# A change to a kernel

A Trainium2 kernel in Tile for eight cores. Each change is traced through the code before it is run; then its result is given, and at the end why.

## The inputs

From the reference program:

~~~python
kernel_name = 'mk_flamingo_gated_d2_seqx_r8_3d45a7'
~~~

The reference program's inputs, by name, type and shape, before any split over the cores:

~~~text
x: bfloat16 [8, 128, 512]
ctx_4096: bfloat16 [8, 128, 512]
mask_1x1xSxS2_ff0: bfloat16 [1, 1, 128, 128]
g_xattn: bfloat16 [2]
g_ffn: bfloat16 [2]
L0_ffn_W_base: bfloat16 [512, 512]
L0_ffn_b_base: bfloat16 [512]
L0_ffn_W_gate: bfloat16 [8, 512]
L0_ffn_A: bfloat16 [8, 16, 512]
L0_ffn_B: bfloat16 [8, 512, 16]
L1_xattn_Wq: bfloat16 [4096, 512]
L1_xattn_Wk: bfloat16 [1024, 512]
L1_xattn_Wv: bfloat16 [1024, 512]
L1_xattn_Wo: bfloat16 [512, 4096]
L1_xattn_q_norm_w: bfloat16 [128]
L1_xattn_k_norm_w: bfloat16 [128]
L1_ffn_lora_A: bfloat16 [8, 16, 512]
L1_ffn_lora_B: bfloat16 [8, 512, 16]
L1_ffn_W: bfloat16 [512, 512]
L1_ffn_bias: bfloat16 [512]
L1_ffn_lora_weights: bfloat16 [8]
~~~

## The kernel

This version passes the check below. Lines that stand in the diff are not repeated here, as marked.

~~~python
import numpy as np
import ml_dtypes
from concourse import mybir
BF = mybir.dt.bfloat16
F32 = mybir.dt.float32
ALU = mybir.AluOpType
ACT = mybir.ActivationFunctionType
AX = mybir.AxisListType
EPS = 1e-5
C8 = ("core_a", "core_b", "hbm")
RG = [list(range(8))]
def input_shard_spec():
    return {
        "x": (C8, None, None),
        "ctx_4096": (C8, None, None),
        "L0_ffn_W_base": (C8, None),
        "L0_ffn_W_gate": (C8, None),
        "L0_ffn_A": (C8, None, None),
        "L0_ffn_B": (None, C8, None),
        "L1_xattn_Wq": (C8, None),
        "L1_xattn_Wk": (C8, None),
        "L1_xattn_Wv": (C8, None),
        "L1_xattn_Wo": (None, C8),
        "L1_ffn_lora_B": (None, C8, None),
        "L1_ffn_W": (C8, None),
    }
def dft_tables():
    L, M = 128, 256
    t, s = np.arange(L), np.arange(M)
    T = {k: np.zeros((L, L)) for k in ("F1", "Fs", "C1", "C2", "VE1", "VE2", "VO1", "VO2", "WO", "IE1", "IE2", "IO1", "IO2")}
    ext = np.zeros((M, L))
    ext[s, np.minimum(s, L - 1)] = 1
    re = lambda f: np.cos(2 * np.pi * f * t / L)
    im = lambda f: -np.sin(2 * np.pi * f * t / L)
    rem = lambda f: np.cos(2 * np.pi * f * s / M) @ ext
    imm = lambda f: -np.sin(2 * np.pi * f * s / M) @ ext
    for k in range(64):
        fe, fo = 2 * k, 2 * k + 1
        z = 0.0 if k == 0 else 1.0
        w = 1.0 if k == 0 else 2.0
        T["F1"][:, k] = re(k)
        T["F1"][:, 64 + k] = re(64) if k == 0 else im(k)
        T["Fs"][:, k] = z * im(k)
        T["Fs"][:, 64 + k] = z * re(k)
        c, sn = np.cos(2 * np.pi * k * t / L), np.sin(2 * np.pi * k * t / L)
        T["C1"][k] = w / L * c
        T["C1"][64 + k] = np.cos(np.pi * t) / L if k == 0 else w / L * c
        T["C2"][k] = z * w / L * sn
        T["C2"][64 + k] = -z * w / L * sn
        T["VE1"][:, k] = rem(fe)
        T["VE1"][:, 64 + k] = rem(128) if k == 0 else imm(fe)
        T["VE2"][:, k] = z * imm(fe)
        T["VE2"][:, 64 + k] = z * rem(fe)
        T["VO1"][:, k] = rem(fo)
        T["VO1"][:, 64 + k] = imm(fo)
        T["VO2"][:, k] = imm(fo)
        T["VO2"][:, 64 + k] = rem(fo)
        T["WO"][:, k] = np.cos(2 * np.pi * fo * t / M)
        T["WO"][:, 64 + k] = -np.sin(2 * np.pi * fo * t / M)
        c, sn = np.cos(2 * np.pi * fe * t / M), np.sin(2 * np.pi * fe * t / M)
        T["IE1"][k] = w / M * c
        T["IE1"][64 + k] = np.cos(np.pi * t) / M if k == 0 else w / M * c
        T["IE2"][k] = -z * w / M * sn
        T["IE2"][64 + k] = z * w / M * sn
        c, sn = np.cos(2 * np.pi * fo * t / M), np.sin(2 * np.pi * fo * t / M)
        T["IO1"][k] = T["IO1"][64 + k] = 2 / M * c
# ... lines 67 to 72 stand in the diff
    T = dft_tables()
    table = np.concatenate([T[k] for k in ORDER], axis=1).astype(ml_dtypes.bfloat16)
    cdram = nc.inline_tensor(np.ascontiguousarray(table), name="cst_tables")
    out = outs[0]
    import contextlib
    es = contextlib.ExitStack()
    with es:
        sb = es.enter_context(tc.sbuf_pool(name="sb", bufs=1))
        wk = es.enter_context(tc.sbuf_pool(name="wk", bufs=2))
        ps = es.enter_context(tc.psum_pool(name="ps", bufs=1))
        def mm_tile(shape, dtype=F32, tag="bg", bufs=2):
            return ps.tile(shape, dtype, tag=tag, bufs=bufs, name=tag)
        ctxT_all = sb.tile([128, 8, 512], BF, name="ctxT_all")
        f0_all = sb.tile([128, 8, 388], BF, name="f0_all")
        f1_all = sb.tile([128, 8, 256], BF, name="f1_all")
        wq_all = [sb.tile([128, 8, 512], BF, name=f"wq_all{i}") for i in range(4)]
        wo_all = [sb.tile([128, 8, 512], BF, name=f"wo_all{i}") for i in range(4)]
        kT_all = sb.tile([128, 8, 128], BF, name="kT_all")
        v_all = sb.tile([128, 8, 128], BF, name="v_all")
        out_all = sb.tile([128, 8, 512], BF, name="out_all")
        shared = [ctxT_all, f0_all, f1_all, *wq_all, *wo_all, kT_all, v_all, out_all]
        cc = es.enter_context(tc.collective(replica_groups=RG, shared_outs=[s[:] for s in shared], sems=len(shared)))
        sems = {id(s): m for s, m in zip(shared, cc.sems)}
        def gather(dst, src):
            inc = cc.remote_dma_broadcast_einops(dst[:], src, remote_sem=sems[id(dst)], repeat="R p f -> S p R f")
            cc.wait_inc(sems[id(dst)], inc, acquire=[dst[:]])
        def a2a(dst, src):
            inc = cc.remote_dma_broadcast_einops(dst[:], src, remote_sem=sems[id(dst)], rearrange="R p S f -> S p R f")
            cc.wait_inc(sems[id(dst)], inc, acquire=[dst[:]])
        es.enter_context(tc.manual_schedule(engines={mybir.EngineType.PE, mybir.EngineType.DVE, mybir.EngineType.Activation, mybir.EngineType.Pool}))
        nc.scalar.preload_act_table_set("natural_log_exp_and_others")
        late = []
        I = {k: v[:] for k, v in ins.items()}
        def bcast(name):
            v = I[name].unsqueeze(0)
            return v.broadcast_to([128, v.shape[1]])
        def load(shape, name, src, eng, is_late=False):
            t = sb.tile(shape, BF, name=name)
            d = eng.dma_start(out=t[:], in_=src)
            if is_late:
                late.append((is_late, d))
            return t
        x = load([128, 512], "x", I["x"][0], nc.sync)
        ctx = load([128, 512], "ctx", I["ctx_4096"][0], nc.scalar)
        cst = sb.tile([128, len(ORDER), 128], BF, name="cst")
        cflat = cst[:].rearrange("p a b -> p (a b)")
        nc.sync.dma_start(out=cflat[:, 0:512], in_=cdram[:, 0:512])
        K = {k: cst[:, i, :] for i, k in enumerate(ORDER)}
        idt = sb.tile([128, 128], BF, name="idt")
        nc.gpsimd.memset(idt[:], 1.0)
        nc.gpsimd.affine_select(idt[:], idt[:], [[-1, 128]], ALU.is_equal, 0.0, base=0, channel_multiplier=1)
        ident = idt[:]
        epst = sb.tile([128, 1], F32, name="epst")
        nc.vector.memset(epst[:], EPS)
        onest = sb.tile([128, 128], BF, name="onest")
        nc.vector.memset(onest[:], 1.0)
        K["ones"] = onest[:]
        g4 = sb.tile([128, 4], BF, name="g4")
        nc.gpsimd.dma_start(out=g4[:, 0:2], in_=bcast("g_xattn"))
        nc.gpsimd.dma_start(out=g4[:, 2:4], in_=bcast("g_ffn"))
        f0r = sb.tile([81, 512], BF, name="f0r")
        nc.sync.dma_start(out=f0r[0:64, :], in_=I["L0_ffn_W_base"])
        nc.sync.dma_start(out=f0r[64:80, :], in_=I["L0_ffn_A"][0])
        nc.scalar.dma_start(out=f0r[80:81, :], in_=I["L0_ffn_W_gate"])
        b0 = load([64, 8, 16], "b0", I["L0_ffn_B"].rearrange("e o r -> o e r"), nc.scalar)
        nc.sync.dma_start(out=cflat[:, 512:], in_=cdram[:, 512:])
        wkr = load([128, 512], "wkr", I["L1_xattn_Wk"], nc.sync)
        wvr = load([128, 512], "wvr", I["L1_xattn_Wv"], nc.sync)
        qkn = sb.tile([128, 2], BF, name="qkn")
        nc.gpsimd.dma_start(out=qkn[:, 0:1], in_=I["L1_xattn_q_norm_w"].unsqueeze(1))
        nc.gpsimd.dma_start(out=qkn[:, 1:2], in_=I["L1_xattn_k_norm_w"].unsqueeze(1))
        wq = load([128, 4, 512], "wq", I["L1_xattn_Wq"].rearrange("(h p) d -> p h d", p=128), nc.sync, True)
        wo = load([128, 4, 512], "wo", I["L1_xattn_Wo"].rearrange("(c p) f -> p c f", p=128), nc.sync, 2)
        bias0 = load([128, 512], "bias0", bcast("L0_ffn_b_base"), nc.sync, 2)
        mask = load([128, 128], "mask", I["mask_1x1xSxS2_ff0"][0, 0], nc.sync, 2)
        a1 = load([128, 512], "a1", I["L1_ffn_lora_A"].rearrange("n r d -> (n r) d"), nc.sync, 2)
        w1r = load([64, 512], "w1r", I["L1_ffn_W"], nc.sync, 2)
        b1 = load([64, 8, 16], "b1", I["L1_ffn_lora_B"].rearrange("e o r -> o e r"), nc.sync, 2)
        cf = load([128, 1], "cf", I["L1_ffn_lora_weights"].unsqueeze(1).broadcast_to([8, 16]), nc.sync, 2)
        bias1 = load([128, 512], "bias1", bcast("L1_ffn_bias"), nc.sync, 2)
        def rsqrt_of(o, i, scale=1.0, bias=None):
            nc.scalar.activation(o, i, ACT.Ln, scale=scale, bias=epst[:, 0:1] if bias is None else bias)
            nc.scalar.activation(o, o, ACT.Exp, scale=-0.5)
        def stats(src):
            st = wk.tile([128, 6], F32, name="st")
            nc.vector.bn_stats(st[:], src)
            mv = wk.tile([128, 2], F32, name="mv")
            nc.vector.bn_aggr(mv[:], st[:])
            return mv
        def transposes(srcs, np_=128):
            tp = mm_tile([128, 4, 128], BF, tag="tr", bufs=1)
            for j, s_ in enumerate(srcs):
                nc.tensor.transpose(tp[:, j, 0:np_], s_, ident[0:np_, 0:np_])
            return tp
        def chunks(t, n=4):
            return [t[:, j * 128:(j + 1) * 128] for j in range(n)]
        B = {}
        def ctx_dft(n, f, tag, bufs):
            p_ = mm_tile([128, 512], tag=tag, bufs=bufs)
            nc.tensor.matmul(p_[:], K[f], ctx[:], start=True, stop=True)
            B[n] = sb.tile([128, 512], BF, name="s" + n)
            nc.scalar.copy(B[n][:], p_[:])
        def hold(level, after):
# ... lines 176 to 181 stand in the diff
        tp = transposes(chunks(ctx))
        mb = sb.tile([128, 1], BF, name="mb")
        nc.vector.tensor_copy(mb[:], mv[:, 0:1])
# ... lines 185 to 205 stand in the diff
            nc.scalar.activation(scr[:], src, ACT.Copy, accum_out=sm[:])
            nc.scalar.mul(sm[:], sm[:], -1.0 / 512)
            nc.scalar.activation(dst, src, ACT.Identity, bias=sm[:, 0:1])
# ... lines 209 to 226 stand in the diff
        nm = sb.tile([128, 4], F32, name="nm")
        for j in range(4):
# ... lines 229 to 276 stand in the diff
        nc.vector.reciprocal(tg[:], tg[:])
        nc.vector.tensor_scalar(tg[:], tg[:], -2.0, 1.0, ALU.mult, ALU.add)
        qk = sb.tile([128, 1], F32, name="qk")
        nc.vector.tensor_scalar(qk[:], qkn[:, 0:1], qkn[:, 1:2], 128.0 ** -0.5, ALU.mult, ALU.mult)
        at = mm_tile([128, 512], tag="acc", bufs=1)
        wpe = mm_tile([128, 512], tag="cr", bufs=3)
        nc.tensor.matmul(wpe[:], K["F1"], WT[:], start=True, stop=True)
        wpp = mm_tile([128, 512], tag="cr", bufs=3)
# ... lines 285 to 297 stand in the diff
        def ksq(hb):
            ksqs[hb] = wk.tile([128, 512], BF, name="ksq")
            nc.scalar.activation(ksqs[hb][:], kps[hb][:].rearrange("p a b -> p (a b)"), ACT.Square)
        def kssq(hb):
            sp = mm_tile([128, 512], tag="sm", bufs=1)
            nc.tensor.matmul(sp[:], K["ones"], ksqs[hb][:], start=True, stop=True)
            rks[hb] = wk.tile([128, 512], F32, name="rk")
            rsqrt_of(rks[hb][:], sp[:], scale=1.0 / 128)
        def kfin(hb):
            nc.vector.scalar_tensor_tensor(kT_m[:, 4 * hb:4 * hb + 4, :].rearrange("p a b -> p (a b)"), kps[hb][:].rearrange("p a b -> p (a b)"), qk[:, 0:1], rks[hb][:], ALU.mult, ALU.mult)
        vps = {}
        def pe_v0(hb, bs):
            if bs[0] == 0:
                vps[hb] = mm_tile([128, 4, 128])
            for b in bs:
                for j in range(4):
                    nc.tensor.matmul(vps[hb][:, b, :], ctxT_all[:, 4 * hb + b, j * 128:(j + 1) * 128], wvT[:, j, :], start=j == 0, stop=j == 3)
# ... lines 315 to 362 stand in the diff
        nc.vector.reciprocal(gs[:], gs[:])
        hw = sb.tile([128, 8, 16], BF, name="hw")
# ... lines 365 to 374 stand in the diff
        sx2 = sb.tile([128, 1], F32, name="sx2")
        nc.vector.scalar_tensor_tensor(x2[:], bp[:], sc0[:, 0:1], xpb[:], ALU.mult, ALU.add, accum_out=sx2[:])
        nc.vector.tensor_scalar(sx2[:], sx2[:], -1.0 / 512, None, ALU.mult)
# ... lines 378 to 386 stand in the diff
        x2T = sb.tile([128, 4, 128], BF, name="x2T")
        nc.vector.tensor_copy(x2T[:], tp[:])
        scr2 = wk.tile([128, 512], BF, name="scrx")
# ... lines 390 to 396 stand in the diff
        NG = len(G)
        st = [dict() for _ in G]
        def pe_q(g):
            i, h0, n = G[g]
            qp = st[g]["qp"] = mm_tile([128, n, 128])
# ... lines 402 to 415 stand in the diff
            for r in range(n):
                nc.tensor.matmul(sq[:, r:r + 1], st[g]["qs"][:, r, :], K["ones"][:, 0:1], start=True, stop=True)
            sp = st[g]["sp"] = mm_tile([128, n, 128], tag="cr", bufs=3)
            for r in range(n):
# ... lines 420 to 446 stand in the diff
            n = G[g][2]
            pt = st[g]["pt"] = mm_tile([128, n, 128], BF, tag="tr", bufs=1)
            for r in range(n):
# ... lines 450 to 466 stand in the diff
                nc.tensor.matmul(acc[:], st[g]["oT"][:, r, :], wo_all[i][:, h0 + r, :], start=g == 0 and r == 0, stop=g == NG - 1 and r == n - 1)
        f1st = {}
        def f1_c(which):
            n_, s_ = {"w1c": (64, w1r), "a1c": (128, a1)}[which]
            d_ = f1st[which] = sb.tile([n_, 512], BF, name=which)
            sm = wk.tile([n_, 1], F32, name="sm" + which)
# ... lines 473 to 552 stand in the diff
        om = sb.tile([128, 512], BF, name="om")
        nc.vector.scalar_tensor_tensor(om[:], op[:], rs3[:, 0:1], x3b[:], ALU.mult, ALU.add)
        gather(out_all, om[:])
        nc.sync.dma_start(out=out[:].rearrange("b t d -> t b d"), in_=out_all[:])
~~~

## The check

Each version is built for the chip and then run in the instruction-level simulator with its race detector on. The run must end, and the outputs must be finite and agree with the reference within bounds. A version can fail by a data race, a semaphore race, a deadlock, NaN or inf, wrong values, a read of memory that it has not written, or a refusal by the build. The simulator fills memory that was never written with NaN and refuses most reads of bytes that still belong to an earlier tile. Tile gives a tile its slot at its first write; tiles of one tag take their slots in the order in which the code first writes them, while other ready work may be reordered; a deadlock over slots is found when the kernel is built.

## Change 1, to the kernel above

~~~diff
--- before.py
+++ after.py
@@ -67,6 +67,65 @@
         T["IO2"][k] = -2 / M * sn
         T["IO2"][64 + k] = 2 / M * sn
     return T
+LAT = {("PE", "DVE"): 0.22, ("PE", "ACT"): 0.22, ("DVE", "PE"): 0.1, ("ACT", "PE"): 0.12, ("DVE", "ACT"): 0.15, ("ACT", "DVE"): 0.15, ("DVE", "POOL"): 0.25, ("POOL", "PE"): 0.15, ("ACT", "POOL"): 0.25}
+SLOTS = {"bg": 2, "cr": 3, "tr": 1, "sm": 1, "qT": 3, "qs": 3, "s": 3, "p": 4, "pn": 6, "pT": 3, "oT": 3}
+def plan(groups, extra, ready, prefer=()):
+    ops = {}
+    def op(name, opts, deps=(), alloc=(), free=(), at=0.0):
+        ops[name] = dict(opts=opts, deps=list(deps), alloc=alloc, free=free, at=at)
+    for g, (i, h0, n) in enumerate(groups):
+        op(("q", g), [("PE", 0.24 * n)], alloc=(("bg", "q", g),), at=ready.get(("wq", i), 0.0))
+        op(("qT", g), [("ACT", 0.1 + 0.095 * n)], [("q", g)], alloc=(("qT", g),), free=(("bg", "q", g),))
+        op(("sq", g), [("DVE", 0.07 + 0.066 * n)], [("qT", g)], alloc=(("qs", g),))
+        op(("s", g), [("PE", 0.09 * n)], [("sq", g), ("qT", g)], alloc=(("sm", g), ("cr", "s", g)), free=(("qT", g), ("qs", g)), at=ready.get("k", 0.0))
+        op(("rq", g), [("ACT", 0.4)], [("s", g)], free=(("sm", g),))
+        op(("stt", g), [("DVE", 0.22 + 0.4 * n)], [("s", g), ("rq", g)], alloc=(("s", g),), free=(("cr", "s", g),))
+        op(("exp", g), [("ACT", 0.39 * n)], [("stt", g)], alloc=(("p", g),), free=(("s", g),))
+        op(("pn", g), [("DVE", 0.12 + 0.165 * n)] if g in prefer else [("POOL", 0.3 + 0.574 * n)], [("exp", g)], alloc=(("pn", g),), free=(("p", g),))
+        op(("t", g), [("PE", 0.065 * n)], [("pn", g)], alloc=(("tr", "t", g),), free=(("pn", g),))
+        op(("pT", g), [("DVE", 0.07 + 0.066 * n)], [("t", g)], alloc=(("pT", g),), free=(("tr", "t", g),))
+        op(("v", g), [("PE", 0.065 * n)], [("pT", g)], alloc=(("cr", "v", g),), free=(("pT", g),), at=ready.get("v", 0.0))
+        op(("oT", g), [("ACT", 0.1 + 0.095 * n), ("DVE", 0.08 + 0.13 * n)], [("v", g)], alloc=(("oT", g),), free=(("cr", "v", g),))
+        op(("o", g), [("PE", 0.26 * n)], [("oT", g)] + ([("o", g - 1)] if g else []), free=(("oT", g),), at=ready.get(("wo", i), 0.0))
+    for e in extra:
+        op(*e)
+    for g, (i, h0, n) in enumerate(groups):
+        for kind, nm in (("q", f"wq{i}"), ("o", f"wo{i}")):
+            if ("pe", nm) in ops:
+                ops[(kind, g)]["deps"].append(("pe", nm))
+    order, done, clock = [], {}, {}
+    taken = {k: [] for k in SLOTS}
+    freed = {}
+    stage = {k: n for n, k in enumerate(("o", "oT", "v", "pT", "t", "pn", "exp", "stt", "rq", "s", "sq", "qT", "q"))}
+    todo = dict(ops)
+    def slot_time(a):
+        k = a[0]
+        if len(taken[k]) < SLOTS[k]:
+            return 0.0
+        return freed.get(taken[k][-SLOTS[k]], -1.0)
+    while todo:
+        best = None
+        for name, o in todo.items():
+            if any(d not in done for d in o["deps"]):
+                continue
+            room = [slot_time(a) for a in o["alloc"]]
+            if any(t < 0 for t in room):
+                continue
+            for e, dur in o["opts"]:
+                s = max([clock.get(e, 0.0), o["at"]] + [done[d][0] + LAT.get((done[d][1], e), 0.1) for d in o["deps"]] + [t + 0.1 for t in room])
+                key = (round(s, 2), name[1] if name[0] in stage else 50, stage.get(name[0], 50), s + dur)
+                if best is None or key < best[0]:
+                    best = (key, name, e, s, dur)
+        _, name, e, s, dur = best
+        o = todo.pop(name)
+        clock[e] = s + dur
+        done[name] = (s + dur, e)
+        for a in o["alloc"]:
+            taken[a[0]].append(a)
+        for a in o["free"]:
+            freed[a] = s + dur
+        order.append((name, e, s, s + dur))
+    return order
 ORDER = ["F1", "Fs", "C1", "C2", "VE1", "VE2", "VO1", "VO2", "WO", "IE1", "IE2", "IO1", "IO2"]
 def kernel(tc, ins, outs):
     nc = tc.nc
@@ -176,6 +235,11 @@
             for l_, d_ in late:
                 if int(l_) == level:
                     tc.add_manual_dep(d_.ins, after.ins.name, mybir.DependencyInfo(mybir.DependencyClass.Sync, mybir.DependencyReason.DATA), reason="late load")
+        def spin(n, tag):
+            t_ = mm_tile([128, 512], tag=tag, bufs={"sm": 1, "cr": 3, "bg": 2}[tag])
+            for _ in range(n):
+                nc.tensor.matmul(t_[:, 0:128], onest[:], onest[:], start=True, stop=True)
+        spin(22, "sm")
         mv = stats(x[:])
         rs = wk.tile([128, 1], F32, name="rs")
         rsqrt_of(rs[:], mv[:, 1:2])
@@ -185,21 +249,21 @@
         Fr = sb.tile([128, 128], BF, name="Fr")
         nc.vector.tensor_scalar(Fr[:], K["F1"], rs[:, 0:1], None, ALU.mult)
         ctx_dft("B1", "F1", "cr", 3)
+        ctx_dft("B2", "Fs", "cr", 3)
         a0p = mm_tile([128, 512], tag="sm", bufs=1)
         nc.tensor.matmul(a0p[:, 0:1], Fr[:], mb[:], start=True, stop=True)
         A = mm_tile([128, 512], tag="cr", bufs=3)
         nc.tensor.matmul(A[:], Fr[:], x[:], start=True, stop=True)
         a0 = wk.tile([128, 1], F32, name="a0")
         nc.vector.tensor_copy(a0[:], a0p[:, 0:1])
-        ctx_dft("B2", "Fs", "cr", 3)
+        X1 = sb.tile([128, 512], BF, name="X1")
+        X2 = sb.tile([128, 512], BF, name="X2")
+        nc.vector.scalar_tensor_tensor(X1[:], A[:], a0[:, 0:1], B["B1"][:], ALU.subtract, ALU.mult)
+        nc.vector.scalar_tensor_tensor(X2[:], A[:], a0[:, 0:1], B["B2"][:], ALU.subtract, ALU.mult)
         ctxT_m = sb.tile([128, 512], BF, name="ctxT_m")
         ctc = nc.vector.tensor_copy(ctxT_m[:], tp[:].rearrange("p a b -> p (a b)"))
         hold(1, ctc)
         gather(ctxT_all, ctxT_m[:])
-        X1 = sb.tile([128, 512], BF, name="X1")
-        X2 = sb.tile([128, 512], BF, name="X2")
-        nc.vector.scalar_tensor_tensor(X1[:], A[:], a0[:, 0:1], B["B1"][:], ALU.subtract, ALU.mult)
-        nc.vector.scalar_tensor_tensor(X2[:], A[:], a0[:, 0:1], B["B2"][:], ALU.subtract, ALU.mult)
         def centre_act(dst, src, n, name):
             scr = sb.tile([n, 512], BF, name="scr" + name)
             sm = sb.tile([n, 1], F32, name="sm" + name)
@@ -209,18 +273,25 @@
         f0c = sb.tile([81, 512], BF, name="f0c")
         centre_act(f0c[:], f0r[:], 81, "f0")
         f0_m = sb.tile([128, 388], BF, name="f0_m")
-        tpb = mm_tile([128, 4, 128], BF, tag="sm", bufs=1)
+        tpb = mm_tile([128, 4, 128], BF, tag="acc", bufs=1)
         nc.tensor.transpose(tpb[:, 0, 0:64], b0[:].rearrange("o e r -> o (e r)"), ident[0:64, 0:64])
         cp = mm_tile([128, 4, 128], tag="cr", bufs=3)
         for j in range(4):
             nc.tensor.matmul(cp[:, j, :], X1[:, j * 128:(j + 1) * 128], K["C1"], start=j == 0, stop=False)
+        for j in range(4):
+            nc.tensor.matmul(cp[:, j, :], X2[:, j * 128:(j + 1) * 128], K["C2"], start=False, stop=j == 3)
         tp = transposes(chunks(f0c), 81)
-        for j in range(4):
-            nc.tensor.matmul(cp[:, j, :], X2[:, j * 128:(j + 1) * 128], K["C2"], start=False, stop=j == 3)
         nc.scalar.copy(f0_m[:, 324:388], tpb[:, 0, 0:64])
         f0e = nc.scalar.copy(f0_m[:, 0:324].rearrange("p (a b) -> p a b", a=4), tp[:, :, 0:81])
         hold(2, f0e)
         gather(f0_all, f0_m[:])
+        wkT = sb.tile([128, 4, 128], BF, name="wkT")
+        wvT = sb.tile([128, 4, 128], BF, name="wvT")
+        for d_, s_ in ((wkT, wkr), (wvT, wvr)):
+            tp = mm_tile([128, 4, 128], BF)
+            for j in range(4):
+                nc.tensor.transpose(tp[:, j, :], s_[:, j * 128:(j + 1) * 128], ident)
+            nc.scalar.copy(d_[:], tp[:])
         m9 = sb.tile([128, 4, 9], F32, name="m9")
         rep = sb.tile([128, 4, 128], F32, name="rep")
         ex = sb.tile([128, 4, 128], BF, name="ex")
@@ -229,48 +300,50 @@
             nc.vector.max(m9[:, j, 0:8], cp[:, j, :])
         nc.vector.tensor_scalar(nm[:], m9[:, :, 0], -1.0, None, ALU.mult)
         for j in range(4):
+            nc.scalar.activation(ex[:, j, :], cp[:, j, :], ACT.Exp, bias=nm[:, j:j + 1])
+        for j in range(4):
             nc.vector.match_replace(rep[:, j, :], m9[:, j, 0:8], cp[:, j, :], -3.0e38)
         nc.vector.tensor_reduce(m9[:, :, 8], rep[:], AX.X, ALU.max)
-        for j in range(4):
-            nc.scalar.activation(ex[:, j, :], cp[:, j, :], ACT.Exp, bias=nm[:, j:j + 1])
-        ctx_dft("VE1", "VE1", "bg", 2)
-        ctx_dft("VE2", "VE2", "bg", 2)
+        ctx_dft("VE1", "VE1", "cr", 3)
+        ctx_dft("VE2", "VE2", "cr", 3)
         dg = sb.tile([128, 4, 128], BF, name="dg")
         Wm = sb.tile([128, 4, 128], BF, name="Wm")
         s9 = sb.tile([128, 4], F32, name="s9")
         for j in range(4):
             nc.vector.scalar_tensor_tensor(Wm[:, j, :], cp[:, j, :], m9[:, j, 8:9], ex[:, j, :], ALU.is_ge, ALU.mult, accum_out=s9[:, j:j + 1])
         nc.vector.reciprocal(s9[:], s9[:])
-        for j in range(4):
-            nc.vector.tensor_scalar(dg[:, j, :], ident, s9[:, j:j + 1], None, ALU.mult)
-        wkT = sb.tile([128, 4, 128], BF, name="wkT")
-        wvT = sb.tile([128, 4, 128], BF, name="wvT")
-        tp = transposes(chunks(wkr))
-        nc.scalar.copy(wkT[:], tp[:])
-        ctx_dft("VO1", "VO1", "bg", 2)
-        ctx_dft("VO2", "VO2", "bg", 2)
+        ctx_dft("VO1", "VO1", "acc", 1)
+        for j in range(4):
+            if j < 2:
+                nc.vector.tensor_scalar(dg[:, j, :], ident, s9[:, j:j + 1], None, ALU.mult)
+            else:
+                nc.scalar.mul(dg[:, j, :], ident, s9[:, j:j + 1])
         kps = [mm_tile([128, 4, 128]) for _ in range(2)]
         def pe_k(hb, js):
             for j in js:
                 nc.tensor.matmul(kps[hb][:], wkT[:, j, :], ctxT_all[:, 4 * hb:4 * hb + 4, j * 128:(j + 1) * 128], start=j == 0, stop=j == 3)
-        def piece(dst, blocks, eng):
-            tp = transposes(blocks)
-            t_ = wk.tile([128, 512], BF, name="wT", bufs=8)
-            (nc.scalar.copy if eng == "act" else nc.vector.tensor_copy)(t_[:], tp[:].rearrange("p a b -> p (a b)"))
+        wTs = {}
+        def piece_t(dst, blocks):
+            wTs[id(dst)] = transposes(blocks)
+        def piece_e(dst, eng):
+            t_ = wk.tile([128, 512], BF, name="wT", bufs=5)
+            (nc.scalar.copy if eng == "ACT" else nc.vector.tensor_copy)(t_[:], wTs[id(dst)][:].rearrange("p a b -> p (a b)"))
             gather(dst, t_[:])
-        def wq_piece(i, eng):
-            piece(wq_all[i], [wq[:, i, j * 128:(j + 1) * 128] for j in range(4)], eng)
-        def wo_piece(h, eng):
-            piece(wo_all[h], [wo[:, c, h * 128:(h + 1) * 128] for c in range(4)], eng)
-        tp = transposes(chunks(wvr))
-        nc.scalar.copy(wvT[:], tp[:])
-        pe_k(0, (0,))
+        def wq_t(i):
+            piece_t(wq_all[i], [wq[:, i, j * 128:(j + 1) * 128] for j in range(4)])
+        def wo_t(h):
+            piece_t(wo_all[h], [wo[:, c, h * 128:(h + 1) * 128] for c in range(4)])
+        pe_k(0, (0, 1, 2, 3))
+        pe_k(1, (0,))
         wt = mm_tile([128, 4, 128], tag="cr", bufs=3)
         for j in range(4):
             nc.tensor.matmul(wt[:, j, :], Wm[:, j, :], dg[:, j, :], start=True, stop=True)
-        pe_k(0, (1,))
         WT = sb.tile([128, 512], BF, name="WT")
         nc.scalar.copy(WT[:], wt[:].rearrange("p a b -> p (a b)"))
+        wq_t(0)
+        piece_e(wq_all[0], "DVE")
+        pe_k(1, (1,))
+        ctx_dft("VO2", "VO2", "sm", 1)
         tg = sb.tile([128, 4], F32, name="tg")
         nc.scalar.activation(tg[:], g4[:], ACT.Exp, scale=2.0)
         nc.vector.tensor_scalar(tg[:], tg[:], 1.0, None, ALU.add)
@@ -285,13 +358,15 @@
         nc.tensor.matmul(wpp[:], K["WO"], WT[:], start=True, stop=True)
         wpo = sb.tile([128, 512], BF, name="wpo")
         nc.scalar.copy(wpo[:], wpp[:])
-        pe_k(0, (2, 3))
+        wpeb = sb.tile([128, 512], BF, name="wpeb")
         ys = []
-        for par, w_ in (("E", wpe), ("O", wpo)):
-            for q in ("1", "2"):
-                y = wk.tile([128, 512], BF, name="y", bufs=4)
-                nc.vector.tensor_tensor(y[:], w_[:], B["V" + par + q][:], ALU.mult)
-                ys.append((K["I" + par + q], y))
+        for w_, q in ((wpe, "E1"), (wpo, "O1"), (wpo, "O2"), (wpeb, "E2")):
+            y = wk.tile([128, 512], BF, name="y", bufs=4)
+            nc.vector.tensor_tensor(y[:], w_[:], B["V" + q][:], ALU.mult)
+            if q == "E1":
+                nc.scalar.copy(wpeb[:], wpe[:])
+            ys.append((K["I" + q], y))
+        pe_k(1, (2, 3))
         ksqs, rks = {}, {}
         kT_m = sb.tile([128, 8, 128], BF, name="kT_m")
         v_m = sb.tile([128, 8, 128], BF, name="v_m")
@@ -315,48 +390,49 @@
         def vfin(hb, eng):
             (nc.scalar.copy if eng == "act" else nc.vector.tensor_copy)(v_m[:, 4 * hb:4 * hb + 4, :], vps[hb][:])
         ksq(0)
-        wq_piece(0, "act")
-        for n in range(2):
-            nc.tensor.matmul(at[:], ys[n][0], ys[n][1][:], start=n == 0, stop=False)
+        wq_t(1)
         kssq(0)
-        for n in range(2, 4):
-            nc.tensor.matmul(at[:], ys[n][0], ys[n][1][:], start=False, stop=n == 3)
+        ksq(1)
+        for n in range(4):
+            nc.tensor.matmul(at[:], ys[n][0], ys[n][1][:], start=n == 0, stop=n == 3)
+        piece_e(wq_all[1], "ACT")
         xb = sb.tile([128, 512], BF, name="xb1")
         sx1 = sb.tile([128, 1], F32, name="sx1")
         nc.vector.scalar_tensor_tensor(xb[:], at[:], tg[:, 0:1], x[:], ALU.mult, ALU.add, accum_out=sx1[:])
-        pe_k(1, (0, 1))
         def act_rstd(name, src, s_):
-            nc.vector.tensor_scalar(s_[:], s_[:], -1.0 / 512, None, ALU.mult)
             scr = wk.tile([128, 512], BF, name="scrx")
             vs = sb.tile([128, 1], F32, name="vs" + name)
-            nc.scalar.activation(scr[:], src[:], ACT.Square, bias=s_[:, 0:1], accum_out=vs[:])
-            rsqrt_of(vs[:], vs[:], scale=1.0 / 512)
+            nc.scalar.activation(scr[:], src[:], ACT.Square, accum_out=vs[:])
+            eb = sb.tile([128, 1], F32, name="eb" + name)
+            nc.vector.scalar_tensor_tensor(eb[:], s_[:], -1.0 / 512 ** 2, s_[:], ALU.mult, ALU.mult)
+            nc.vector.tensor_scalar(eb[:], eb[:], EPS, None, ALU.add)
+            rsqrt_of(vs[:], vs[:], scale=1.0 / 512, bias=eb[:, 0:1])
             return vs
+        tp = mm_tile([128, 4, 128], BF, tag="cr", bufs=3)
+        for j in range(4):
+            nc.tensor.transpose(tp[:, j, :], xb[:, j * 128:(j + 1) * 128], ident)
         rs = act_rstd("1", xb, sx1)
-        tp = mm_tile([128, 4, 128], BF, tag="cr", bufs=3)
-        for j in range(4):
-            nc.tensor.transpose(tp[:, j, :], xb[:, j * 128:(j + 1) * 128], ident)
-        kfin(0)
         x1T = sb.tile([128, 4, 128], BF, name="x1T")
         nc.vector.tensor_copy(x1T[:], tp[:])
+        kssq(1)
+        kfin(0)
         xpb = sb.tile([128, 512], F32, name="xpb")
         nc.gpsimd.tensor_scalar(xpb[:], bias0[:], tg[:, 2:3], None, ALU.mult)
         nc.gpsimd.tensor_tensor(xpb[:], xpb[:], xb[:], ALU.add)
-        pe_k(1, (2,))
         hg = mm_tile([128, 8, 17], tag="cr", bufs=3)
         for j in range(4):
             nc.tensor.matmul(hg[:], x1T[:, j, :], f0_all[:, :, j * 81 + 64:j * 81 + 81], start=j == 0, stop=j == 3)
+        wq_t(2)
         g8 = wk.tile([128, 8], F32, name="g8")
         nc.vector.max(g8[:], hg[:, :, 16])
-        nb = wk.tile([128, 1], F32, name="nb")
-        nc.vector.tensor_scalar(nb[:], g8[:, 0:1], rs[:, 0:1], -1.0, ALU.mult, ALU.mult)
+        gl = wk.tile([128, 8], F32, name="gl")
+        nc.vector.tensor_scalar(gl[:], hg[:, :, 16], g8[:, 0:1], None, ALU.subtract)
         ge = wk.tile([128, 8], F32, name="ge")
-        nc.scalar.activation(ge[:], hg[:, :, 16], ACT.Exp, bias=nb[:, 0:1], scale=rs[:, 0:1])
+        nc.scalar.activation(ge[:], gl[:], ACT.Exp, scale=rs[:, 0:1])
         bp = mm_tile([128, 512], tag="acc", bufs=1)
         for j in range(4):
             nc.tensor.matmul(bp[:].rearrange("p (a b) -> p a b", a=8), x1T[:, j, :], f0_all[:, :, j * 81:j * 81 + 64], start=j == 0, stop=False)
-        pe_k(1, (3,))
-        ksq(1)
+        piece_e(wq_all[2], "ACT")
         gw = wk.tile([128, 8], F32, name="gw")
         gs = wk.tile([128, 1], F32, name="gs")
         nc.vector.scalar_tensor_tensor(gw[:], hg[:, :, 16], g8[:, 1:2], ge[:], ALU.is_ge, ALU.mult, accum_out=gs[:])
@@ -365,10 +441,15 @@
         nc.vector.scalar_tensor_tensor(hw[:], hg[:, :, 0:16], gs[:, 0:1], gw[:].unsqueeze(2).broadcast_to([128, 8, 16]), ALU.mult, ALU.mult)
         tp = mm_tile([128, 4, 128], BF, tag="cr", bufs=3)
         nc.tensor.transpose(tp[:, 0, :], hw[:].rearrange("p a b -> p (a b)"), ident)
-        kssq(1)
+        pe_v0(0, (0,))
+        kfin(1)
+        a2a(kT_all, kT_m[:])
         hwT = sb.tile([128, 128], BF, name="hwT")
         nc.vector.tensor_copy(hwT[:], tp[:, 0, :])
         nc.tensor.matmul(bp[:].rearrange("p (a b) -> p a b", a=8), hwT[:], f0_all[:, :, 324:388], start=False, stop=True)
+        pe_v0(0, (1, 2, 3))
+        vfin(0, "act")
+        pe_v0(1, (0, 1))
         sc0 = wk.tile([128, 1], F32, name="sc0")
         nc.vector.tensor_tensor(sc0[:], rs[:], tg[:, 2:3], ALU.mult)
         x2 = sb.tile([128, 512], F32, name="x2")
@@ -378,9 +459,6 @@
         xb2 = sb.tile([128, 512], BF, name="xb2")
         nc.vector.tensor_scalar(xb2[:, 0:256], x2[:, 0:256], sx2[:, 0:1], None, ALU.add)
         nc.scalar.activation(xb2[:, 256:512], x2[:, 256:512], ACT.Identity, bias=sx2[:, 0:1])
-        wq_piece(1, "act")
-        kfin(1)
-        a2a(kT_all, kT_m[:])
         tp = mm_tile([128, 4, 128], BF, tag="cr", bufs=3)
         for j in range(4):
             nc.tensor.transpose(tp[:, j, :], xb2[:, j * 128:(j + 1) * 128], ident)
@@ -390,7 +468,12 @@
         eps1 = sb.tile([128, 1], F32, name="eps1")
         nc.scalar.activation(scr2[:], xb2[:], ACT.Square, accum_out=eps1[:])
         nc.vector.tensor_scalar(eps1[:], eps1[:], EPS / 512, EPS * EPS, ALU.mult, ALU.add)
+        pe_v0(1, (2, 3))
+        vfin(1, "act")
+        a2a(v_all, v_m[:])
         x2b = sb.tile([128, 512], F32, name="x2b")
+        nc.gpsimd.tensor_scalar(x2b[:], bias1[:], tg[:, 3:4], None, ALU.mult)
+        nc.gpsimd.tensor_tensor(x2b[:], x2b[:], x2[:], ALU.add)
         acc = mm_tile([128, 512], tag="acc", bufs=1)
         G = [(i, 4 * hb, 4) for i in range(4) for hb in range(2)]
         G = G[:-1] + [(3, 4, 2), (3, 6, 2)]
@@ -402,14 +485,16 @@
             for r in range(n):
                 for j in range(4):
                     nc.tensor.matmul(qp[:, r, :], wq_all[i][:, h0 + r, j * 128:(j + 1) * 128], x2T[:, j, :], start=j == 0, stop=j == 3)
-        def dve_q(g):
-            n = G[g][2]
-            st[g]["qT"] = wk.tile([128, n, 128], BF, name="qT")
-            nc.vector.tensor_copy(st[g]["qT"][:], st[g]["qp"][:])
-        def act_sq(g):
-            n = G[g][2]
-            st[g]["qs"] = wk.tile([128, n, 128], BF, name="qs")
-            nc.scalar.activation(st[g]["qs"][:], st[g]["qp"][:], ACT.Square)
+        def evac(eng, d_, s_):
+            (nc.scalar.copy if eng == "ACT" else nc.vector.tensor_copy)(d_, s_)
+        def do_qT(g, eng):
+            n = G[g][2]
+            st[g]["qT"] = wk.tile([128, n, 128], BF, name="qT", bufs=3)
+            evac(eng, st[g]["qT"][:], st[g]["qp"][:])
+        def do_sq(g):
+            n = G[g][2]
+            st[g]["qs"] = wk.tile([128, n, 128], BF, name="qs", bufs=3)
+            nc.vector.tensor_tensor(st[g]["qs"][:], st[g]["qT"][:], st[g]["qT"][:], ALU.mult)
         def pe_s(g):
             i, h0, n = G[g]
             sq = st[g]["sq"] = mm_tile([128, 512], tag="sm", bufs=1)
@@ -420,27 +505,27 @@
                 nc.tensor.matmul(sp[:, r, :], st[g]["qT"][:, r, :], kT_all[:, h0 + r, :], start=True, stop=True)
         def act_rq(g):
             n = G[g][2]
-            rq = st[g]["rq"] = wk.tile([128, n], F32, name="rq")
+            rq = st[g]["rq"] = wk.tile([128, n], F32, name="rq", bufs=6)
             rsqrt_of(rq[:], st[g]["sq"][:, 0:n], scale=1.0 / 128, bias=eps1[:, 0:1])
         def dve_s(g):
             n = G[g][2]
-            s = st[g]["s"] = wk.tile([128, n, 128], F32, name="s")
+            s = st[g]["s"] = wk.tile([128, n, 128], F32, name="s", bufs=3)
             for r in range(n):
                 nc.vector.scalar_tensor_tensor(s[:, r, :], st[g]["sp"][:, r, :], st[g]["rq"][:, r:r + 1], mask[:], ALU.mult, ALU.add)
-            nx = st[g]["nx"] = wk.tile([128, n], F32, name="nx")
+            nx = st[g]["nx"] = wk.tile([128, n], F32, name="nx", bufs=6)
             nc.vector.tensor_reduce(nx[:], s[:], AX.X, ALU.max, negate=True)
         def act_exp(g):
             n = G[g][2]
-            p = st[g]["p"] = wk.tile([128, n, 128], BF, name="p")
-            den = st[g]["den"] = wk.tile([128, n], F32, name="den")
+            p = st[g]["p"] = wk.tile([128, n, 128], BF, name="p", bufs=4)
+            den = st[g]["den"] = wk.tile([128, n], F32, name="den", bufs=6)
             for r in range(n):
                 nc.scalar.activation(p[:, r, :], st[g]["s"][:, r, :], ACT.Exp, bias=st[g]["nx"][:, r:r + 1], accum_out=den[:, r:r + 1])
-        def norm(g):
-            n = G[g][2]
-            pn = st[g]["pn"] = wk.tile([128, n, 128], BF, name="pn")
-            rd = wk.tile([128, n], F32, name="rd")
+        def norm(g, eng):
+            n = G[g][2]
+            pn = st[g]["pn"] = wk.tile([128, n, 128], BF, name="pn", bufs=6)
+            rd = wk.tile([128, n], F32, name="rd", bufs=6)
             nc.vector.reciprocal(rd[:], st[g]["den"][:])
-            e_ = nc.gpsimd if g < NG - 3 else nc.vector
+            e_ = nc.gpsimd if eng == "POOL" else nc.vector
             for r in range(n):
                 e_.tensor_scalar(pn[:, r, :], st[g]["p"][:, r, :], rd[:, r:r + 1], None, ALU.mult)
         def pe_t(g):
@@ -450,17 +535,17 @@
                 nc.tensor.transpose(pt[:, r, :], st[g]["pn"][:, r, :], ident)
         def dve_t(g):
             n = G[g][2]
-            st[g]["pT"] = wk.tile([128, n, 128], BF, name="pT")
+            st[g]["pT"] = wk.tile([128, n, 128], BF, name="pT", bufs=3)
             nc.vector.tensor_copy(st[g]["pT"][:], st[g]["pt"][:])
         def pe_v(g):
             i, h0, n = G[g]
             ot = st[g]["ot"] = mm_tile([128, n, 128], tag="cr", bufs=3)
             for r in range(n):
                 nc.tensor.matmul(ot[:, r, :], v_all[:, h0 + r, :], st[g]["pT"][:, r, :], start=True, stop=True)
-        def act_v(g):
-            n = G[g][2]
-            st[g]["oT"] = wk.tile([128, n, 128], BF, name="oT")
-            nc.scalar.copy(st[g]["oT"][:], st[g]["ot"][:])
+        def do_v(g, eng):
+            n = G[g][2]
+            st[g]["oT"] = wk.tile([128, n, 128], BF, name="oT", bufs=3)
+            evac(eng, st[g]["oT"][:], st[g]["ot"][:])
         def pe_o(g):
             i, h0, n = G[g]
             for r in range(n):
@@ -473,80 +558,60 @@
             nc.vector.tensor_reduce(sm[:], s_[:], AX.X, ALU.add)
             nc.vector.tensor_scalar(sm[:], sm[:], -1.0 / 512, None, ALU.mult)
             nc.vector.tensor_scalar(d_[:], s_[:], sm[:, 0:1], None, ALU.add)
-        def f1_b():
-            tp = transposes([b1[:].rearrange("o e r -> o (e r)")], 64)
+        def f1_bt():
+            f1st["tp"] = transposes([b1[:].rearrange("o e r -> o (e r)")], 64)
+        def f1_be():
             cf2 = sb.tile([128, 1], F32, name="cf2")
             nc.vector.tensor_scalar(cf2[:], cf[:], 2.0, None, ALU.mult)
             b1T = f1st["b1T"] = sb.tile([128, 64], BF, name="b1T")
-            nc.vector.tensor_scalar(b1T[:], tp[:, 0, 0:64], cf2[:, 0:1], None, ALU.mult)
+            nc.vector.tensor_scalar(b1T[:], f1st["tp"][:, 0, 0:64], cf2[:, 0:1], None, ALU.mult)
         def f1_mm():
-            fp = mm_tile([128, 4, 64], tag="cr", bufs=3)
+            fp = f1st["fp"] = mm_tile([128, 4, 64], tag="cr", bufs=3)
             for j in range(4):
                 nc.tensor.matmul(fp[:, j, :], f1st["a1c"][:, j * 128:(j + 1) * 128], f1st["b1T"][:], start=True, stop=False)
                 nc.tensor.matmul(fp[:, j, :], f1st["w1c"][:, j * 128:(j + 1) * 128], ident[0:64, 0:64], start=False, stop=True)
+        def f1_e():
             f1_m = sb.tile([128, 256], BF, name="f1_m")
-            nc.scalar.copy(f1_m[:], fp[:].rearrange("p a b -> p (a b)"))
+            nc.scalar.copy(f1_m[:], f1st["fp"][:].rearrange("p a b -> p (a b)"))
             gather(f1_all, f1_m[:])
-        def on(f, g):
-            if 0 <= g < NG:
-                f(g)
-        def lag(it, normal, short):
-            return [g for g in range(NG) if it == g + (short if g >= NG - 3 else normal)]
-        for it in range(NG + 5):
-            on(pe_s, it - 1)
-            on(act_rq, it - 1)
-            if it == 0:
-                f1_c("w1c")
-                pe_q(0)
-                act_sq(0)
-                dve_q(0)
-                pe_v0(0, (0, 1, 2, 3))
-                vfin(0, "act")
-                pe_v0(1, (0, 1, 2, 3))
-                vfin(1, "act")
-                a2a(v_all, v_m[:])
-                wq_piece(2, "act")
-                f1_c("a1c")
-                continue
-            on(act_exp, it - 2)
-            for g in lag(it, 4, 3):
-                pe_t(g)
-                dve_t(g)
-            on(dve_s, it - 1)
-            on(pe_q, it)
-            for g in lag(it, 4, 3):
-                pe_v(g)
-            on(act_sq, it)
-            on(dve_q, it)
-            for g in lag(it, 4, 3):
-                act_v(g)
-            for g in lag(it, 5, 4):
-                pe_o(g)
-            on(norm, it - 2)
-            if it == 1:
-                wo_piece(0, "act")
-                wq_piece(3, "act")
-                nc.gpsimd.tensor_scalar(x2b[:], bias1[:], tg[:, 3:4], None, ALU.mult)
-                nc.gpsimd.tensor_tensor(x2b[:], x2b[:], x2[:], ALU.add)
-            if it == 2:
-                wo_piece(1, "dve")
-                wo_piece(2, "dve")
-            if it == 3:
-                wo_piece(3, "dve")
-                f1_b()
-                f1_mm()
+        extra = []
+        for name, at_ in (("wo0", 0.5), ("wq3", 1.0), ("wo1", 3.0), ("wo2", 5.0), ("wo3", 7.0)):
+            extra.append((("pt", name), [("PE", 0.26)], (), (("tr", name),), (), at_))
+            extra.append((("pe", name), [("ACT", 0.48), ("DVE", 0.34)], (("pt", name),), (), (("tr", name),), at_))
+        extra += [
+            (("f1", "w1c"), [("DVE", 1.3)], (), (), (), 0.0),
+            (("f1", "a1c"), [("DVE", 1.3)], (("f1", "w1c"),), (), (), 0.0),
+            (("f1", "bt"), [("PE", 0.1)], (), (("tr", "bt"),), (), 8.0),
+            (("f1", "be"), [("DVE", 0.3)], (("f1", "bt"),), (), (("tr", "bt"),), 8.0),
+            (("f1", "mm"), [("PE", 0.7)], (("f1", "be"), ("f1", "a1c")), (("cr", "mm"),), (), 8.0),
+            (("f1", "e"), [("ACT", 0.27)], (("f1", "mm"),), (), (("cr", "mm"),), 8.0),
+        ]
+        ready = {("wq", 2): 2.0, ("wq", 3): 8.0, "k": 1.0, "v": 5.0, ("wo", 0): 6.0, ("wo", 1): 12.0, ("wo", 2): 15.0, ("wo", 3): 18.0}
+        dst = {f"wo{i}": wo_all[i] for i in range(4)}
+        dst.update({f"wq{i}": wq_all[i] for i in range(4)})
+        run = {
+            "q": lambda g, e: pe_q(g), "qT": do_qT, "sq": lambda g, e: do_sq(g), "s": lambda g, e: pe_s(g),
+            "rq": lambda g, e: act_rq(g), "stt": lambda g, e: dve_s(g), "exp": lambda g, e: act_exp(g), "pn": norm,
+            "t": lambda g, e: pe_t(g), "pT": lambda g, e: dve_t(g), "v": lambda g, e: pe_v(g), "oT": do_v, "o": lambda g, e: pe_o(g),
+            "pt": lambda n, e: (wq_t if n[1] == "q" else wo_t)(int(n[2])), "pe": lambda n, e: piece_e(dst[n], e),
+            "f1": lambda n, e: {"w1c": lambda: f1_c(n), "a1c": lambda: f1_c(n), "bt": f1_bt, "be": f1_be, "mm": f1_mm, "e": f1_e}[n](),
+        }
+        for (kind, arg), eng, t0, t1 in plan(G, extra, ready, (3, 6, NG - 1)):
+            run[kind](arg, eng)
         xb3 = sb.tile([128, 512], BF, name="xb3")
         sx3 = sb.tile([128, 1], F32, name="sx3")
         nc.vector.scalar_tensor_tensor(xb3[:], acc[:], tg[:, 1:2], x2[:], ALU.mult, ALU.add, accum_out=sx3[:])
         rs3 = act_rstd("3", xb3, sx3)
         x3b = sb.tile([128, 512], F32, name="x3b")
         nc.vector.scalar_tensor_tensor(x3b[:], acc[:], tg[:, 1:2], x2b[:], ALU.mult, ALU.add)
+        spin(8, "bg")
         tp = mm_tile([128, 4, 128], BF, tag="cr", bufs=3)
         for j in range(4):
             nc.tensor.transpose(tp[:, j, :], xb3[:, j * 128:(j + 1) * 128], ident)
         x3T = sb.tile([128, 4, 128], BF, name="x3T")
         nc.vector.tensor_copy(x3T[:], tp[:])
         nc.vector.tensor_tensor(rs3[:], rs3[:], tg[:, 3:4], ALU.mult)
+        spin(5, "bg")
         op = mm_tile([128, 512], tag="cr", bufs=3)
         for j in range(4):
             nc.tensor.matmul(op[:].rearrange("p (a b) -> p a b", a=8), x3T[:, j, :], f1_all[:, :, j * 64:(j + 1) * 64], start=j == 0, stop=j == 3)
~~~

### Trace

1. Hunks in order.
 - `LAT`, `SLOTS` and `plan`: host code that orders the attention ops.
 - `spin`: 22 matmuls into tag "sm".
 - `B2` moves up, and X1/X2 move before the `ctxT_m` copy.
 - `tpb` goes to "acc", the C2 matmuls precede the f0c transposes, and the wkT/wvT transposes go to "bg".
 - The exps precede `match_replace`. VE1/VE2 go to "cr", VO1 to "acc", VO2 to "sm". Half of `dg` moves to ACT.
 - `piece` splits into `piece_t`/`piece_e`, with `wT` bufs 8 to 5.
 - `wpeb` is new and the y order changes. The pe_k, ksq and kssq calls move.
 - `act_rstd` uses E[x²] − mean². The gate uses `gl`. The v projection and x2b move up.
 - Attention tiles get explicit bufs, the q squares move to DVE, the loop becomes `plan`, and two spins are added at the end.

2. PSUM space. Tags are bg 2, cr 3, tr 1, sm 1, acc 1, which is 8 banks of 2 KiB. Every new tile is at most 512 fp32, and no tag's bufs changed. It fits exactly.

3. Could the slot order of "cr" deadlock before attention? First writes are B1, B2, A, cp, VE1, VE2, wt, wpe, wpp, tp(xb), hg, tp(hw), tp(xb2).
 - cp takes B1's slot after its ACT copy. VE2 takes A's after X1/X2, which now stand earlier.
 - By wt's first write cp's slot is free too: the last reader, the `Wm` line, is above it.
 - tp(xb) takes wt's after `WT`. hg takes wpp's after `wpo`. tp(hw) takes wpe's after product E1 and the `wpeb` copy. tp(xb2) takes tp(xb)'s after `x1T`.
 Every release comes from code printed earlier, so per-engine program order makes no cycle.

4. The other tags.
 - "sm": spin, a0p (copied to a0), VO2 (ACT copy), kssq(0), kssq(1), then the `sq` tiles.
 - "acc": tpb, whose copy to `f0_m` precedes VO1; then at, bp, acc.
 - "bg": two weight transposes, each copied at once, then kps[0] and kps[1]. `pe_v0(0, (0,))` takes kps[0]'s slot after `kfin(0)`. `pe_v0(1, (0, 1))` follows `kfin(1)`. qp of groups 0 and 1 follow vfin(0) and vfin(1).
 - "tr": each `wq_t` follows the previous `piece_e`.
 No slot waits on later code.

5. Does interleaving break an accumulation? cp gets C1 with `start=j == 0`, then C2 with start=False. The first start clears the bank's bits, so columns j=1..3 overwrite and C2 adds, as the Trainium skill's page on PSUM describes. kps[1] spans other matmuls, but those sit in other banks. In `pe_v0`, each b's start clears the bits and not the data of finished blocks. bp stays open across pe_v0 in a different bank. All three hold.

6. Does any moved read lack its writer?
 - X2 reads `B["B2"]`, created above it. y E2 reads `wpeb`, copied in the first loop trip.
 - `K["I" + q]` and `B["V" + q]` are paired for E1, O1, O2, E2.
 - `ksq(1)` follows `pe_k(1, (2, 3))`, and `kfin(1)` follows `kssq(1)`.
 - `a2a(kT_all...)` follows both kfins, and `a2a(v_all...)` both vfins.
 - spin reads `onest`, memset earlier by DVE.
 - x2b reads bias1, tg and x2, all written above.
 Tile supplies the waits for each.

7. Values in `act_rstd`. s is now the raw sum. eb = s·(−1/512²)·s + EPS = EPS − mean², and Ln takes ss/512 + eb, which is variance plus EPS. The old form scaled s in place. No printed line reads sx1 or sx3 afterwards. For the gate, exp(rs·(h − max)) equals the old exp(rs·h − rs·max). The `wpeb` rounding to bf16 matches what wpo already has. The numbers agree to rounding.

8. Does `plan` emit a legal order? A reused slot needs `freed.get(taken[k][-SLOTS[k]], -1.0)` to be nonnegative, so the freeing op is emitted first.
 - The frees are true: qT reads qp and sq reads qT; s frees qT and qs; rq frees sm; stt frees sp; and so on through o.
 - Unplanned rq, nx, den and rd have 6 buffers; the cr (3), s (3) and p (4) limits bound rq, nx and den, and rd is written and read within one norm.
 - Middle trip: group 3 normalises on DVE and may overtake group 2 on Pool. o(3) then waits on `("o", g - 1)`, holding one oT of three; oT(2) still finds a slot.
 - Last: group 8 may pass group 7, giving order 6, 8, 7, which also drains.
 - Could `best` stay None with all cr slots held by s? That needs s 3, p 4 and pn 6 full besides the three cr, or 16 groups, and there are 9.
 acc's start is at g=0 and its stop at g=8, kept in order by the o chain.

9. Dispatch. "wo0"[1] is "o" and "wq3"[1] is "q". `wTs` is keyed by the same tile objects. q of i=3 depends on `("pe", "wq3")`, and o on each wo piece. f1 mm depends on a1c, itself after w1c, and on be. The local `dst` dict does not disturb functions whose parameter has that name.

10. `wT` now has 5 slots for 8 pieces, so the sixth write reuses wq0's source. Is the outgoing broadcast finished? The source is an operand of the traced broadcast, and Tile's release depends on all accessors, so the write waits. How that broadcast reports its source as read is in no printed line.

11. SBUF bytes per partition, small tiles padded to 32.
 - Shared: 8192+6208+4096+65536+4096+8192 = 96320.
 - Loads and constants: 22144.
 - Other sb tiles: 44936 large, 24 padding of f0_m, 256 hwT, 640 small = 45856.
 - wk: wT 5120, y 4096, ksq 2048, rk 4096, scrx 2048, attention 3072+3072+6144+4096+6144+3072+3072 = 28672, small 1536 = 47616.
 The total is 211936 against about 208 KiB (about 212,800), leaving about 900 bytes. It fits narrowly, and the skill gives the limit as approximate.

12. Operands. Pool touches only SBUF (pn, p, x2b). `nc.scalar.mul(dg[:, j, :], ident, s9[:, j:j + 1])` takes a per-partition scale, which ScalarE supports as a pointer operand. DVE's `sq` reads one SBUF tile twice, in one quadrant. cp read by ACT and then DVE shares a bank, and Tile serialises engines on a bank.

13. Weighing. No certain fault appears. The riskiest new access is the sixth `wT` write over a broadcast source, closed by Tile's release on all accessors; next is the thin space margin. The forecast is a pass.

Verdict before the run: it passes the check (chance of passing: 77 in 100).

### Result

The version passed the check.

## Why change 1 passed

A near version deadlocked:

~~~text
concourse.bass_interp.DeadlockException: Deadlock detected!
Tile oT_1010 (needed by I-1011, InstTensorCopy from kernel.py::488) is waiting for a slot of tag 'oT' (without tag= or offset=, a tile's tag is its name) of pool 'wk' (bufs=3); all of that tag's slots are held by oT_929, oT_950, oT_964.
If the tiles on a line above must be live at the same time, raise bufs= for their tag or give some of them another tag.
Core 0, ins I-1029, InstTensorTensor from kernel.py::496 deadlocked waiting for instruction I-1011, InstTensorCopy from kernel.py::488 to start in instruction I-1029
[cut]
~~~

From that version to this one:

~~~diff
--- before.py
+++ after.py
@@ -69,5 +69,5 @@
     return T
 LAT = {("PE", "DVE"): 0.22, ("PE", "ACT"): 0.22, ("DVE", "PE"): 0.1, ("ACT", "PE"): 0.12, ("DVE", "ACT"): 0.15, ("ACT", "DVE"): 0.15, ("DVE", "POOL"): 0.25, ("POOL", "PE"): 0.15, ("ACT", "POOL"): 0.25}
-SLOTS = {"bg": 2, "cr": 3, "tr": 1, "sm": 1}
+SLOTS = {"bg": 2, "cr": 3, "tr": 1, "sm": 1, "qT": 3, "qs": 3, "s": 3, "p": 4, "pn": 6, "pT": 3, "oT": 3}
 def plan(groups, extra, ready, prefer=()):
     ops = {}
@@ -75,18 +75,17 @@
         ops[name] = dict(opts=opts, deps=list(deps), alloc=alloc, free=free, at=at)
     for g, (i, h0, n) in enumerate(groups):
-        op(("q", g), [("PE", 0.24 * n)], alloc=("bg",), at=ready.get(("wq", i), 0.0))
-        op(("qT", g), [("ACT", 0.1 + 0.095 * n)], [("q", g)], free=("bg",))
-        op(("sq", g), [("DVE", 0.07 + 0.066 * n)], [("qT", g)])
-        op(("s", g), [("PE", 0.09 * n)], [("sq", g), ("qT", g)], alloc=("sm", "cr"), at=ready.get("k", 0.0))
-        op(("rq", g), [("ACT", 0.4)], [("s", g)], free=("sm",))
-        op(("stt", g), [("DVE", 0.22 + 0.4 * n)], [("s", g), ("rq", g)], free=("cr",))
-        op(("exp", g), [("ACT", 0.39 * n)], [("stt", g)])
-        fast = [("DVE", 0.12 + 0.165 * n)]
-        op(("pn", g), fast if g in prefer else [("POOL", 0.3 + 0.574 * n)], [("exp", g)])
-        op(("t", g), [("PE", 0.065 * n)], [("pn", g)], alloc=("tr",))
-        op(("pT", g), [("DVE", 0.07 + 0.066 * n)], [("t", g)], free=("tr",))
-        op(("v", g), [("PE", 0.065 * n)], [("pT", g)], alloc=("cr",), at=ready.get("v", 0.0))
-        op(("oT", g), [("ACT", 0.1 + 0.095 * n), ("DVE", 0.08 + 0.13 * n)], [("v", g)], free=("cr",))
-        op(("o", g), [("PE", 0.26 * n)], [("oT", g)], at=ready.get(("wo", i), 0.0))
+        op(("q", g), [("PE", 0.24 * n)], alloc=(("bg", "q", g),), at=ready.get(("wq", i), 0.0))
+        op(("qT", g), [("ACT", 0.1 + 0.095 * n)], [("q", g)], alloc=(("qT", g),), free=(("bg", "q", g),))
+        op(("sq", g), [("DVE", 0.07 + 0.066 * n)], [("qT", g)], alloc=(("qs", g),))
+        op(("s", g), [("PE", 0.09 * n)], [("sq", g), ("qT", g)], alloc=(("sm", g), ("cr", "s", g)), free=(("qT", g), ("qs", g)), at=ready.get("k", 0.0))
+        op(("rq", g), [("ACT", 0.4)], [("s", g)], free=(("sm", g),))
+        op(("stt", g), [("DVE", 0.22 + 0.4 * n)], [("s", g), ("rq", g)], alloc=(("s", g),), free=(("cr", "s", g),))
+        op(("exp", g), [("ACT", 0.39 * n)], [("stt", g)], alloc=(("p", g),), free=(("s", g),))
+        op(("pn", g), [("DVE", 0.12 + 0.165 * n)] if g in prefer else [("POOL", 0.3 + 0.574 * n)], [("exp", g)], alloc=(("pn", g),), free=(("p", g),))
+        op(("t", g), [("PE", 0.065 * n)], [("pn", g)], alloc=(("tr", "t", g),), free=(("pn", g),))
+        op(("pT", g), [("DVE", 0.07 + 0.066 * n)], [("t", g)], alloc=(("pT", g),), free=(("tr", "t", g),))
+        op(("v", g), [("PE", 0.065 * n)], [("pT", g)], alloc=(("cr", "v", g),), free=(("pT", g),), at=ready.get("v", 0.0))
+        op(("oT", g), [("ACT", 0.1 + 0.095 * n), ("DVE", 0.08 + 0.13 * n)], [("v", g)], alloc=(("oT", g),), free=(("cr", "v", g),))
+        op(("o", g), [("PE", 0.26 * n)], [("oT", g)] + ([("o", g - 1)] if g else []), free=(("oT", g),), at=ready.get(("wo", i), 0.0))
     for e in extra:
         op(*e)
@@ -96,8 +95,13 @@
                 ops[(kind, g)]["deps"].append(("pe", nm))
     order, done, clock = [], {}, {}
-    slots = {k: [0.0] * n for k, n in SLOTS.items()}
-    held = {k: [] for k in SLOTS}
+    taken = {k: [] for k in SLOTS}
+    freed = {}
     stage = {k: n for n, k in enumerate(("o", "oT", "v", "pT", "t", "pn", "exp", "stt", "rq", "s", "sq", "qT", "q"))}
     todo = dict(ops)
+    def slot_time(a):
+        k = a[0]
+        if len(taken[k]) < SLOTS[k]:
+            return 0.0
+        return freed.get(taken[k][-SLOTS[k]], -1.0)
     while todo:
         best = None
@@ -105,10 +109,9 @@
             if any(d not in done for d in o["deps"]):
                 continue
-            if any(len(held[a]) >= SLOTS[a] for a in o["alloc"]):
-                continue
-            if name[0] == "o" and name[1] > 0 and ("o", name[1] - 1) in todo:
+            room = [slot_time(a) for a in o["alloc"]]
+            if any(t < 0 for t in room):
                 continue
             for e, dur in o["opts"]:
-                s = max([clock.get(e, 0.0), o["at"]] + [done[d][0] + (LAT.get((done[d][1], e), 0.1)) for d in o["deps"]] + [slots[a][0] + 0.1 for a in o["alloc"]])
+                s = max([clock.get(e, 0.0), o["at"]] + [done[d][0] + LAT.get((done[d][1], e), 0.1) for d in o["deps"]] + [t + 0.1 for t in room])
                 key = (round(s, 2), name[1] if name[0] in stage else 50, stage.get(name[0], 50), s + dur)
                 if best is None or key < best[0]:
@@ -119,9 +122,7 @@
         done[name] = (s + dur, e)
         for a in o["alloc"]:
-            slots[a].pop(0)
-            held[a].append(name)
+            taken[a[0]].append(a)
         for a in o["free"]:
-            held[a].pop(0)
-            slots[a].append(s + dur)
+            freed[a] = s + dur
         order.append((name, e, s, s + dur))
     return order
@@ -576,13 +577,13 @@
         extra = []
         for name, at_ in (("wo0", 0.5), ("wq3", 1.0), ("wo1", 3.0), ("wo2", 5.0), ("wo3", 7.0)):
-            extra.append((("pt", name), [("PE", 0.26)], (), ("tr",), (), at_))
-            extra.append((("pe", name), [("ACT", 0.48), ("DVE", 0.34)], (("pt", name),), (), ("tr",), at_))
+            extra.append((("pt", name), [("PE", 0.26)], (), (("tr", name),), (), at_))
+            extra.append((("pe", name), [("ACT", 0.48), ("DVE", 0.34)], (("pt", name),), (), (("tr", name),), at_))
         extra += [
             (("f1", "w1c"), [("DVE", 1.3)], (), (), (), 0.0),
             (("f1", "a1c"), [("DVE", 1.3)], (("f1", "w1c"),), (), (), 0.0),
-            (("f1", "bt"), [("PE", 0.1)], (), ("tr",), (), 8.0),
-            (("f1", "be"), [("DVE", 0.3)], (("f1", "bt"),), (), ("tr",), 8.0),
-            (("f1", "mm"), [("PE", 0.7)], (("f1", "be"), ("f1", "a1c")), ("cr",), (), 8.0),
-            (("f1", "e"), [("ACT", 0.27)], (("f1", "mm"),), (), ("cr",), 8.0),
+            (("f1", "bt"), [("PE", 0.1)], (), (("tr", "bt"),), (), 8.0),
+            (("f1", "be"), [("DVE", 0.3)], (("f1", "bt"),), (), (("tr", "bt"),), 8.0),
+            (("f1", "mm"), [("PE", 0.7)], (("f1", "be"), ("f1", "a1c")), (("cr", "mm"),), (), 8.0),
+            (("f1", "e"), [("ACT", 0.27)], (("f1", "mm"),), (), (("cr", "mm"),), 8.0),
         ]
         ready = {("wq", 2): 2.0, ("wq", 3): 8.0, "k": 1.0, "v": 5.0, ("wo", 0): 6.0, ("wo", 1): 12.0, ("wo", 2): 15.0, ("wo", 3): 18.0}
~~~

The order that `plan` emits becomes program order on four manually scheduled engines, so a tile written before the op that frees its slot can deadlock. The place that failed in the near version is `oT`, with `bufs=3`: `o` runs in group order, while groups 3, 6 and 8 normalise on DVE and may reach `do_v` ahead of an earlier group.

In the near version `SLOTS` had only four of the five PSUM tags and `oT` took no slot in the model, so a fourth `oT` could be emitted before the `o` that frees the oldest. The build stopped there: `oT_1010` waits while `oT_929`, `oT_950` and `oT_964` hold all three slots. Which groups these are is not printed; likely one is needed only after `oT_1010`'s group or after work queued behind its copy.

Now `alloc=(("oT", g),)` on `oT` and `free=(("oT", g),)` on `o` put the tag in the model, and `return freed.get(taken[k][-SLOTS[k]], -1.0)` refuses a fourth tile until the third last taken has been freed. Keying by tile also replaces `held[a].pop(0)`, which freed whichever holder was oldest. The rule comes from the message and the code: all slots held means the writer waits.

On a chip. No chip run of this version is shown, and a pass in the simulator leaves that open.

The trace in hindsight. The forecast was right. Step 8 decided it: each reuse needs its freeing op emitted first. Its middle trip asserts that "oT(2) still finds a slot" without running the planner; the pass settles that a complete order exists.

Step 8 is incomplete at "the three cr, or 16 groups": `s`, `p` and `pn` full of live tiles with cr held by `s` ops is 3 + 3 + 4 + 6 = 16 groups, but `slot_time` looks only at the tile taken `SLOTS[k]` takes ago, so a tag can block with fewer live. Under that rule this block still needs at least 6 + 1 + 1 + 3 = 11 groups, more than the 9 there are. It is also not the only block, since cr is also taken by `v` and `mm`, and `oT` can fill too.

Step 10 rested on how the broadcast reports its source as read, which is not printed, and step 11 left a thin margin; the pass settles that the build found room and that the simulator saw no fault in the `wT` reuse.

To carry over. When a host-side planner fixes per-engine order, check that every tag with limited `bufs` either appears in its slot model, keyed by tile, with the freeing op emitted before the reuse, or is freed by work that is sure to be emitted before the reuse, as `rq`, `nx`, `den`, `rd` and `wT` are here.
